# A change to a kernel

A Trainium2 kernel in raw Bass. Each change is traced through the code before it is run; then its result is given, and at the end why.

## The inputs

The reference program's inputs, by name, type and shape:

~~~text
L0_attn_x: float32 [8, 512, 512]
L0_attn_Wq: float32 [512, 1024]
L0_attn_Wk: float32 [512, 256]
L0_attn_Wv: float32 [512, 256]
L0_attn_Wo: float32 [1024, 512]
L0_attn_lambda_q1: float32 [32]
L0_attn_lambda_k1: float32 [32]
L0_attn_lambda_q2: float32 [32]
L0_attn_lambda_k2: float32 [32]
L0_attn_gn_w: float32 [1024]
L0_attn_gn_b: float32 [1024]
L0_ffn_gate_w: float32 [8, 512]
L0_ffn_w_gate: float32 [8, 512, 352]
L0_ffn_w_up: float32 [8, 512, 352]
L0_ffn_w_down: float32 [8, 352, 512]
~~~

## The kernel

This version passes the check below. Parts that the changes do not touch are left out, as marked.

~~~python
from contextlib import ExitStack
import math
import numpy as np
import concourse.bass as bass
from concourse import mybir
F32 = mybir.dt.float32
F32R = mybir.dt.float32r
BF16 = mybir.dt.bfloat16
I32 = mybir.dt.int32
U32 = mybir.dt.uint32
ALU = mybir.AluOpType
ACT = mybir.ActivationFunctionType
AX = mybir.AxisListType.X
P = 128
B, T, D = 8, 512, 512
H, KV, DH = 16, 4, 32
HD = 2 * DH
RK = H // KV
NT = T // P
DC = D // P
FC = H * HD // P
E, TOPK, I = 8, 2, 352
N = B * T
R = N + P
MT = (TOPK * N + E * (P - 1)) // P + 1
# ... lines 26 to 31 left out
UNITS = [(0, (0, 1)), (0, (2, 3)), (1, (0, 1)), (1, (2, 3))] + [(i, (h,)) for i in (2, 3) for h in range(RK)]
NU = len(UNITS)
UB = NU * KV
assert UB % 6 == 0
LAG_T, LAG_V = 3, 4
SEQ = [("q", 2), ("q", 3), ("k", 1), ("q", 4), ("q", 5), ("q", 6), ("q", 7), ("k", 0), ("q", 0), ("q", 1), ("v", 0), ("v", 1)]
PER = len(SEQ)
# ... lines 39 to 47 stand in the diff
for _i in range(NT):
    for _q in range(4):
        TAIL_PE[OP0 + 4 * _i + _q] = [("oproj", _i, _q)]
for _i in range(NT):
    TAIL_PE[OP0 + 19 + _i] = [("xT", _i)]
TAIL_PE[OP0 + 23] = [("logits", 0, 0)]
TAIL_PE[OP0 + 24] = [("logits", 0, 1)]
TAIL_PE[OP0 + 26] = [("rank", 0)]
TAIL_ORDER = [("ctxT", c) for c in range(FC)] + [("gn", 0)] + [("oproj", i) for i in range(NT)] \
    + [("xT", i) for i in range(NT)] + [("logits", 0), ("rank", 0)]
TAIL_N = len(TAIL_ORDER)
def layer_kernel(nc, x, xT_d, wT_d, wv_d, wo_d, lam_d, gnw_d, gnb_d, gate_d, wg_d, wu_d, wd_d,
                 rope_d, ident_d, identb_d, maskb_d, tri_d, avg_d, small_d, plan_d, out):
    x1_dram = nc.dram_tensor("x1_rows", [N, D], F32, kind="Internal").ap()
    xs_dram = nc.dram_tensor("expert_in_rows", [E * R, D], F32, kind="Internal").ap()
    ys_dram = nc.dram_tensor("expert_out_rows", [MT * P, D], F32, kind="Internal").ap()
    wsplit_dram = nc.dram_tensor("wqk_split", [P, NGRP, DC, 2, P], F32, kind="Internal").ap()
    xint_dram = nc.dram_tensor("xT_rows", [P, B, DC, T], F32, kind="Internal").ap()
# ... lines 66 to 96 left out
def attention_block(nc, x, xT_d, wT_d, wv_d, wo_d, lam_d, gnw_d, gnb_d, gate_d, rope_d,
                    ident_d, identb_d, maskb_d, tri_d, avg_d, small_d, x1_dram, xs_dram, wsplit_dram, xint_dram,
                    ident, ones, slots, wts, msum):
    with ExitStack() as ctx:
        def sb(name, shape, dt=F32):
            return ctx.enter_context(nc.sbuf_tensor(name, shape, dt))
        def pb(name, shape, dt=F32):
            return ctx.enter_context(nc.psum_tensor(name, shape, dt))
        def sem(name):
            return ctx.enter_context(nc.semaphore(name))
        wqk = [sb(f"wqk{r}", [P, DC, 2, P], F32R) for r in range(2)]
        wv = sb("wv", [P, DC, 2, KV * HD], F32R)
        wo = sb("wo", [P, FC, D])
        gate = sb("gate", [P, DC, E])
        rope_t = sb("rope_t", [P, 4, T])
# ... lines 112 to 118 left out
        lam_in = sb("lam_in", [P, 4, DH])
        lam_pr = sb("lam_pr", [P, 2, DH])
        lam_s = sb("lam_s", [P, 2])
        lam_e = sb("lam_e", [P, 2])
        neg_lam = sb("neg_lam", [P, 1])
        eps_t = sb("eps_t", [P, 1])
# ... lines 125 to 130 stand in the diff
        kT = [sb(f"kT{r}", [P, 2, T], F32R) for r in range(KV)]
        vnext = sb("vnext", [P, NT, KV * HD])
        vals = [sb(f"vals{r}", [P, NT, HD]) for r in range(KV)]
        neg_max = [sb(f"neg_max{r}", [P, 4]) for r in range(3)]
        sums = [sb(f"sums{r}", [P, NT, 2, RK]) for r in range(2)]
        rsum = [sb(f"rsum{r}", [P, NT, 2, RK]) for r in range(2)]
        rho = [sb(f"rho{r}", [P, NT, RK]) for r in range(2)]
        expd = [sb(f"expd{r}", [P, 1024]) for r in range(3)]
        mixed = [sb(f"mixed{r}", [P, 512]) for r in range(3)]
        probsT = [sb(f"probsT{r}", [P, 512]) for r in range(2)]
        ctxn = sb("ctxn", [P, NT, H * HD])
        ctxT = sb("ctxT", [P, FC, T])
# ... lines 143 to 152 left out
        x1 = sb("x1", [P, NT, D])
# ... lines 154 to 173 left out
        prep = pb("prep", [P, 512])
# ... lines 175 to 184 left out
        wh_ready = sem("wh_ready")
        wl_ready = sem("wl_ready")
        wsplit_early = sem("wsplit_early")
        wsplit_stored = sem("wsplit_stored")
# ... lines 189 to 195 stand in the diff
        lo_done = sem("lo_done")
        stacked = [sem(f"stacked{r}") for r in range(2)]
        scores_ready = sem("scores_ready")
        max_ready = sem("max_ready")
        exp_done = sem("exp_done")
        rsum_step = sem("rsum_step")
        rho_step = sem("rho_step")
        mix_ready = sem("mix_ready")
        pT_full = sem("pT_full")
# ... lines 205 to 224 left out
        scattered = sem("scattered")
# ... lines 226 to 228 left out
        def apart(e):
            e.sem_inc(waited, 1)
        def at_least(e, s, v):
            if not isinstance(v, int) or v > 0:
                e.wait_ge(s, v)
# ... lines 234 to 246 left out
        def fill_no(b, idx):
            return LEAD + PER * b + idx + 1
        def group_no(b, idx):
            return LEAD - 2 + NGRP * b + idx
        def half(b, idx):
            return (LEAD - 2 + idx) % 2
# ... lines 253 to 258 left out
        def tail_bank_free(e, b, *task):
            n = TAIL_ORDER.index(task)
            if n == 0:
                return
            before = TAIL_ORDER[n - 1]
            if before in ACT_TAIL:
                e.wait_ge(tail_act, b * len(ACT_TAIL) + ACT_TAIL.index(before) + 1)
            else:
                e.wait_ge(tail_dve, b * len(DVE_TAIL) + DVE_TAIL.index(before) + 1)
        def batches(eng, body, end):
            body(0, True, False)
            with eng.Fori(1, B - 1) as b:
                body(b, False, False)
            body(B - 1, False, True)
            end(B)
        def steps(b, first, last):
            for s in range(UB):
                yield s, s // NU, b * UB + s
        def lagged(b, s, lag, first):
# ... lines 278 to 286 stand in the diff
            sp.dma_start(x1[:], xT_d[:, 0]).then_inc(xT_in, 16)
            for i in range(3):
                sp.dma_start(raw_group(i), wT_d[:, i]).then_inc(wraw_in[min(i, 1)], 16)
            for dst, src in ((rope_t[:], rope_d), (lam_in[:], lam_d.unsqueeze(0).broadcast_to([P, 4, DH])),
                             (ident[:], ident_d), (identb[:], identb_d), (maskb[:], maskb_d)):
                sp.dma_start(dst, src).then_inc(consts_in, 16)
            sp.dma_start(raw_v, wv_d).then_inc(wraw_in[2], 16)
            for i in range(3, NGRP):
                sp.dma_start(raw_group(i), wT_d[:, i]).then_inc(wraw_in[3], 16)
# ... lines 296 to 301 stand in the diff
                for side, done in ((0, hi_done), (1, lo_done)):
                    sp.wait_ge(done, n + 1)
                    apart(sp)
                    for r in range(4):
                        if kind == "q":
# ... lines 307 to 311 left out
                        for k in blocks:
                            sp.dma_start(dst[k * DH:(k + 1) * DH, :].bitcast(F32),
                                         parts[r2][r * DH:(r + 1) * DH, side, :].bitcast(F32)).then_inc(stacked[r2], 16)
            for i, g in enumerate(HEAD[:LEAD - 2]):
                sp.wait_ge(wl_ready, i + 1)
# ... lines 317 to 322 stand in the diff
                sp.dma_start(wsplit_dram[:, SEQ.index(g)], HOME[g].bitcast(F32)).then_inc(wsplit_stored, 16)
            for b in range(1, B):
                sp.dma_start(xint_dram[:, b], xT_d[:, b]).then_inc(xint_in, 16)
            sp.wait_ge(wsplit_early, 16 * 2)
            sp.wait_ge(wsplit_stored, 16 * 8)
            def load_x(b):
                at_least(sp, x1_stored, 16 * b)
                apart(sp)
                at_least(sp, scattered, 16 * NT * TOPK * b)
                apart(sp)
                sp.dma_start(x1[:], x[b].rearrange("(i p) d -> p i d", p=P)).then_inc(x_in, 16)
            def store_x1(b):
                sp.wait_ge(x1_ready, NT * (b + 1))
                apart(sp)
                sp.dma_start(x1_dram[bass.ds(b * T, T), :].rearrange("(i p) d -> p i d", p=P), x1[:]) \
# ... lines 338 to 348 stand in the diff
                            sp.wait_ge(xint_in, 16 * (B - 1))
# ... lines 350 to 355 stand in the diff
                if not first:
                    store_x1(b - 1)
            def end(b):
                load_x(b - 1)
                store_x1(b - 1)
                sp.wait_ge(x1_stored, 16 * b)
# ... lines 362 to 424 stand in the diff
                if part == 0:
                    at_least(pe, prep_out, count - 1)
                if kind == "v":
                    here = slice((2 * j + part) * P, (2 * j + part + 1) * P)
                    o = prep[:, part * KV * HD:(part + 1) * KV * HD]
# ... lines 430 to 433 left out
                else:
                    for c in range(2 * part, 2 * part + 2):
                        nc.tensor.matmul(prep[:], w[:, c, 0, :], xh[:, c, :], start=(c == 0), stop=False)
                        nc.tensor.matmul(prep[:], w[:, c, 0, :], xl[:, c, :], start=False, stop=False)
                        mm = nc.tensor.matmul(prep[:], w[:, c, 1, :], xh[:, c, :], start=False, stop=(c == DC - 1))
                if part == 1:
                    mm.then_inc(prep_full, 1)
            def scores(b, s, u, kv):
                i, heads = UNITS[s % NU]
                if s % NU == 0:
                    idx = (-1, 1, 4, 6)[kv]
                    for k in (idx, idx - 1):
                        pe.wait_ge(stacked[half(b, k)], stack_total(b, k))
                at_least(pe, exp_done, u - 1)
                slot, w = (256, 256) if i < 2 else (512, P * (i + 1))
# ... lines 449 to 456 left out
            def transposes(sl, u):
                i, heads = UNITS[sl % NU]
                pe.wait_ge(mix_ready, u + 1)
# ... lines 460 to 465 left out
                mm.then_inc(pT_full, 1)
            def values(sl, u):
                i, heads = UNITS[sl % NU]
                kv = sl // NU
                pe.wait_ge(pT_out, u + 1)
                if sl % NU == 0:
                    pe.wait_ge(vals_ready, batch_reg[0] * KV + kv + 1)
                if heads[0] == 0:
                    at_least(pe, ctx_scaled, tiles_before(sl, u))
                for a, h in enumerate(heads):
                    for j in range(i + 1):
                        o = (a * (i + 1) + j) * P
                        mm = nc.tensor.matmul(O[:, h, :], probsT[sl % 2][:, o:o + P], vals[kv][:, j, :],
                                              start=(j == 0), stop=(j == i))
                mm.then_inc(ctx_full, 1)
# ... lines 481 to 488 left out
            def tail_task(b, task):
                kind = task[0]
                if kind == "ctxT":
                    c = task[1]
                    if c % (FC // KV) == 0:
                        pe.wait_ge(ctx_scaled, (b * KV + c // (FC // KV) + 1) * NT)
# ... lines 495 to 520 left out
                elif kind == "logits":
# ... lines 522 to 527 left out
                    if task[2] == 1:
                        mm.then_inc(tail_full, 1)
                else:
                    pe.wait_ge(member_ready, b + 1)
                    tail_bank_free(pe, b, *task)
# ... lines 533 to 537 left out
                        mm = nc.tensor.matmul(o, tri[:], member[:, i, :], start=False, stop=True)
                    mm.then_inc(tail_full, 1)
            def body(b, first, last):
                batch_reg[0] = b
                for s, kv, u in steps(b, first, last):
# ... lines 543 to 553 stand in the diff
                            pe.wait_ge(w_in[idx % 2], 16 * (b * (NGRP // 2) + idx // 2))
                        fill_part(*SEQ[idx], 0, wqk[idx % 2][:], fill_no(b, idx))
                    if not first:
                        for task in TAIL_PE.get(s, []):
                            tail_task(b - 1, task)
            def end(b):
                batch_reg[0] = b
                for s in range(LAG_V):
                    if s < LAG_T:
                        transposes(*lagged(b, s, LAG_T, False))
                    values(*lagged(b, s, LAG_V, False))
                for s in sorted(TAIL_PE):
                    for task in TAIL_PE[s]:
                        tail_task(b - 1, task)
            pe.wait_ge(xl_ready, 1)
            for i, (kind, j) in enumerate(HEAD):
                pe.wait_ge(wl_ready, min(i, LEAD - 2) + 1)
                for part in range(2):
                    fill_part(kind, j, part, HOME.get((kind, j)), i + 1)
# ... lines 573 to 575 left out
            batches(nc.tensor, body, end)
        @block.scalar
        def _(act):
            def take_v(j, count, before):
                act.wait_ge(prep_full, count)
                at_least(act, vals_ready, before)
                nc.scalar.activation(vnext[:, 2 * j:2 * j + 2, :].rearrange("p t f -> p (t f)"), prep[:], ACT.Copy) \
                  .then_inc(prep_out, 1)
            def exps(s, u):
                i, heads = UNITS[s % NU]
                kv = s // NU
                act.wait_ge(max_ready, u + 1)
                at_least(act, mix_ready, u - 2)
                slot, w = (256 if i < 2 else 512), P * (i + 1)
# ... lines 590 to 596 left out
            def take_probsT(sl, u):
                i, heads = UNITS[sl % NU]
                w = len(heads) * (i + 1) * P
                act.wait_ge(pT_full, u + 1)
                at_least(act, ctx_full, u - 1)
                nc.scalar.activation(probsT[sl % 2][:, 0:w], PTp[:, 0:w], ACT.Copy).then_inc(pT_out, 1)
            def tail_task(b, task):
                kind = task[0]
                if kind == "ctxT":
                    c = task[1]
                    act.wait_ge(tail_full, tail_count(b, *task))
                    nc.scalar.activation(ctxT[:, c, :], tail[:], ACT.Copy).then_inc(tail_act, 1)
                elif kind == "xT":
                    act.wait_ge(tail_full, tail_count(b, *task))
                    nc.scalar.activation(ctxT[:, task[1], :], tail[:], ACT.Copy).then_inc(tail_act, 1)
                elif kind == "gn":
                    act.wait_ge(gvar_ready, b + 1)
                    nc.scalar.activation(gsd[:], gvar[:], ACT.Sqrt, bias=eps_t[:, 0:1]).then_inc(gsd_ready, 1)
                elif kind == "ln":
                    act.wait_ge(mv_ready, b + 1)
                    nc.scalar.activation(xsd[:], mv[:, :, 1], ACT.Sqrt, bias=eps_t[:, 0:1]).then_inc(xsd_ready, 1)
                elif kind == "wt":
                    act.wait_ge(dl_ready, b + 1)
                    nc.scalar.activation(ed[:], dl[:], ACT.Exp).then_inc(ed_ready, 1)
# ... lines 621 to 623 left out
            mine = {s: list(v) for s, v in TAIL_PE.items()}
# ... lines 625 to 628 left out
            def body(b, first, last):
                for s, kv, u in steps(b, first, last):
                    if lagged(b, s, LAG_T, first):
                        take_probsT(*lagged(b, s, LAG_T, first))
# ... lines 633 to 639 stand in the diff
                        for task in mine.get(s, []):
                            tail_task(b - 1, task)
            def end(b):
                for s in range(LAG_T):
                    take_probsT(*lagged(b, s, LAG_T, False))
                for s in sorted(mine):
                    for task in mine[s]:
                        tail_task(b - 1, task)
            round_x(0, x1[:])
            for i, g in enumerate(WORDER):
                act.wait_ge(wraw_in[(0, 1, 1, 2)[i] if i < 4 else 3], 16 * ((1, 2, 2, 1)[i] if i < 4 else 7))
                if g == "v":
                    nc.scalar.activation(wv[:, :, 0, :], raw_v, ACT.Copy).then_inc(wh_ready, 1)
                    continue
# ... lines 654 to 657 left out
            for j in range(2):
                take_v(j, LEAD - 1 + j, 0)
            act.wait_ge(lam_step, 3)
            nc.scalar.activation(lam_e[:], lam_s[:], ACT.Exp).then_inc(lam_exp, 1)
            batches(nc.scalar, body, end)
        @block.vector
        def _(dve):
# ... lines 665 to 677 stand in the diff
                slot, w, k = (256 if i < 2 else 512), P * (i + 1), 2 * len(heads)
                v = S[s % 2][:, 0:k * slot].rearrange("p (k w) -> p k w", w=slot)[:, :, 0:w]
                nc.vector.tensor_reduce(neg_max[s % 3][:, 0:k], v, AX, ALU.max, negate=True).then_inc(max_ready, 1)
            def inverse_sums(sl, u):
                i, heads = UNITS[sl % NU]
                kv = sl // NU
                h0, nh = heads[0], len(heads)
                dve.wait_ge(exp_done, u + 1)
                L, Q = sums[kv % 2], rsum[kv % 2]
                nc.vector.reciprocal(Q[:, i, :, h0:h0 + nh], L[:, i, :, h0:h0 + nh]).then_inc(rsum_step, 1)
            def ratios(sl, u):
                i, heads = UNITS[sl % NU]
                kv = sl // NU
                h0, nh = heads[0], len(heads)
                L, Q, rr = sums[kv % 2], rsum[kv % 2], rho[kv % 2]
                dve.wait_ge(rsum_step, u + 1)
# ... lines 694 to 711 stand in the diff
                if heads[-1] != RK - 1:
                    return
                dve.wait_ge(ctx_full, u + 1)
                if i == 0 and not (isinstance(b, int) and b == 0):
                    dve.wait_ge(tail_full, tail_count(b - 1, "ctxT", (kv + 1) * (FC // KV) - 1))
                nc.vector.tensor_tensor(ctxn[:, i, kv * RK * HD:(kv + 1) * RK * HD].rearrange("p (h d) -> p h d", h=RK),
                                        O[:], rsum[kv % 2][:, i, 0, :].unsqueeze(2).broadcast_to([P, RK, HD]),
                                        ALU.mult).then_inc(ctx_scaled, 1)
            links = [0]
            LINKS = 21
            def link(b, ins):
                links[0] += 1
                ins.then_inc(t_step, 1)
                dve.wait_ge(t_step, b * LINKS + links[0])
            def tail_work(b, what, j):
                if what == "bn":
                    dve.wait_ge(tail_act, b * len(ACT_TAIL) + j + 1)
                    ins = nc.vector.bn_stats(out=bn[:, j, :], in_=ctxT[:, j, :])
# ... lines 730 to 732 left out
                elif what == "gstats":
                    for c in range(FC):
                        ins = nc.vector.bn_aggr(st[:, c, :], bn[:, c, :])
# ... lines 736 to 738 left out
                    nc.vector.tensor_tensor(st2[:, :, 1], st2[:, :, 1], st[:, :, 1], ALU.add).then_inc(st_ready, 1)
                elif what == "gvar":
                    dve.wait_ge(tail_full, tail_count(b, "gn", 0))
                    ins = nc.vector.tensor_copy(gst[:].rearrange("p c s -> p (c s)"), tail[:, 0:2 * FC])
                    ins.then_inc(tail_dve, 1)
                    dve.wait_ge(tail_dve, b * len(DVE_TAIL) + 1)
                    link(b, nc.vector.tensor_tensor(gvar[:], gst[:, :, 0], gst[:, :, 0], ALU.mult))
                    nc.vector.tensor_tensor(gvar[:], gst[:, :, 1], gvar[:], ALU.subtract).then_inc(gvar_ready, 1)
# ... lines 747 to 754 left out
                elif what == "norm":
                    ins = nc.vector.tensor_scalar(ctxT[:, j, :], ctxT[:, j, :], gsc[:, j:j + 1], gbi[:, j:j + 1],
                                                  ALU.mult, ALU.add)
                    if j == FC - 1:
                        ins.then_inc(norm_ready, 1)
                elif what == "resid":
# ... lines 761 to 763 left out
                    nc.vector.tensor_tensor(x1[:, j, :], tail[:], x1[:, j, :], ALU.add).then_inc(tail_dve, 1)
# ... lines 765 to 767 left out
                    ins = nc.vector.bn_aggr(mv[:, j, :], bx[:, j, :])
                    if j == NT - 1:
                        ins.then_inc(mv_ready, 1)
                elif what == "ln":
# ... lines 772 to 774 left out
                    nc.vector.tensor_scalar(x1[:, j, :], x1[:, j, :], mv[:, j, 0:1], xrs[:, j:j + 1],
                                            ALU.subtract, ALU.mult).then_inc(x1_ready, 1)
                elif what == "route":
# ... lines 778 to 781 left out
                    for i in range(NT):
                        ins = nc.vector.max(top[:, i, :], lg[:, i, :])
                    link(b, ins)
                    apart(dve)
                    for i in range(NT):
                        ins = nc.vector.max_index(topi[:, i, :], top[:, i, :], lg[:, i, :])
                    link(b, ins)
                    nc.vector.tensor_tensor(dl[:], top[:, :, 1], top[:, :, 0], ALU.subtract).then_inc(dl_ready, 1)
                    link(b, nc.vector.tensor_copy(topf[:], topi[:, :, 0:2]))
                    for k in range(TOPK):
                        ins = nc.vector.tensor_tensor(pick[:, k], small[:, 0], topf[:, :, k:k + 1].broadcast_to([P, NT, E]),
                                                      ALU.is_equal)
                    link(b, ins)
                    nc.vector.tensor_tensor(member[:], pick[:, 0], pick[:, 1], ALU.add).then_inc(member_ready, 1)
                elif what == "slots":
                    dve.wait_ge(tail_full, tail_count(b, "rank", 0))
                    nc.vector.tensor_tensor(rank[:].rearrange("p i e -> p (i e)"), tail[:, 0:NT * E],
                                            small[:, 1].rearrange("p i e -> p (i e)"), ALU.add).then_inc(tail_dve, 1)
# ... lines 800 to 809 left out
                    link(b, nc.vector.tensor_scalar(ed1[:], ed[:], 1.0, None, ALU.add))
                    link(b, nc.vector.reciprocal(wts[:, here, 0], ed1[:]))
                    nc.vector.tensor_tensor(wts[:, here, 1], ed[:], wts[:, here, 0], ALU.mult)
            mine = {c + 4: [("bn", c)] for c in range(FC)}
            mine[11] = mine.get(11, []) + [("gstats", 0)]
# ... lines 815 to 823 left out
            mine[OP0 + 26] = [("slots", 0)]
            def body(b, first, last):
                links[0] = 0
                for s, kv, u in steps(b, first, last):
# ... lines 828 to 843 stand in the diff
                        low_x(b + 1, xl[:].bitcast(F32))
                    if not first:
                        for what, j in mine.get(s, []):
                            tail_work(b - 1, what, j)
# ... lines 848 to 856 stand in the diff
                    for what, j in mine[s]:
                        tail_work(b - 1, what, j)
                assert links[0] == LINKS, links[0]
            def low_x(b, src):
                dve.wait_ge(xh_ready, b + 1)
                nc.vector.tensor_tensor(xl[:], src, xh[:].bitcast(F32), ALU.subtract).then_inc(xl_ready, 1)
# ... lines 863 to 865 left out
            low_x(0, x1[:])
            def low_w(i):
# ... lines 868 to 872 left out
                    raw, home = raw_group(RAW.index(g)), HOME[g]
                nc.vector.tensor_tensor(home[:, :, 1, :], raw, home[:, :, 0, :].bitcast(F32), ALU.subtract).then_inc(wl_ready, 1)
            for i in range(3):
                low_w(i)
            dve.wait_ge(consts_in, 16 * NCONST)
# ... lines 878 to 884 stand in the diff
            nc.vector.tensor_tensor(lam_pr[:], lv[:, :, 0], lv[:, :, 1], ALU.mult).then_inc(lam_step, 1)
            dve.wait_ge(lam_step, 2)
            nc.vector.tensor_reduce(lam_s[:], lam_pr[:], AX, ALU.add).then_inc(lam_step, 1)
            dve.wait_ge(lam_exp, 1)
            nc.vector.scalar_tensor_tensor(out=neg_lam[:], in0=lam_e[:, 1:2], scalar=-LAMBDA_INIT, in1=lam_e[:, 0:1],
                                           op0=ALU.add, op1=ALU.subtract).then_inc(lam_ready, 1)
            dve.wait_ge(lam_ready, 1)
            batches(nc.vector, body, end)
def plan_block(nc, plan_d, load_weights, xs_dram, ones, msum, slots, out_slots, exp_tab, row_tab):
    with ExitStack() as ctx:
        def sb(name, shape, dt=F32):
            return ctx.enter_context(nc.sbuf_tensor(name, shape, dt))
        def sem(name):
            return ctx.enter_context(nc.semaphore(name))
# ... lines 899 to 944 left out
        def _(dve):
            links = [0]
            def link(ins):
                links[0] += 1
                ins.then_inc(chain, 1)
# ... lines 950 to 962 left out
            for e in range(1, E):
                ins = nc.vector.tensor_scalar(hop[:, e - 1, :], sf[:], float(e * R), gap[:, e - 1:e], ALU.is_ge, ALU.mult)
# ... lines 965 to 983 left out
def expert_block(nc, wgu, wd, ew_in, load_weights, xs_dram, ys_dram, x1_dram, x_early, x_early_in, ident, exp_tab, row_tab):
    with ExitStack() as ctx:
        def sb(name, shape, dt=F32):
            return ctx.enter_context(nc.sbuf_tensor(name, shape, dt))
        def pb(name, shape):
            return ctx.enter_context(nc.psum_tensor(name, shape, F32))
        def sem(name):
            return ctx.enter_context(nc.semaphore(name))
# ... lines 992 to 1018 left out
        def _(sp):
            def load(k, r, wait):
# ... lines 1021 to 1023 left out
                sp.dma_start(xin[r][:], xs_dram[bass.ds(row, P), :]).then_inc(rows_in[r], 16)
# ... lines 1025 to 1031 left out
            with nc.sync.Fori(E - 1, E - 1 + EARLY) as m:
# ... lines 1033 to 1035 left out
                sp.dma_start(x_early[:, bass.ds(t, 1), :].rearrange("p a d -> p (a d)"),
                             x1_dram[bass.ds(t * P, P), :]).then_inc(x_early_in, 16)
# ... lines 1038 to 1041 left out
        def _(act):
# ... lines 1043 to 1052 left out
            def store(k, r):
                act.wait_ge(y_out, k + 1)
                act.dma_start(ys_dram[bass.ds(k * P, P), :], yo[r][:]).then_inc(y_stored[r], 16)
# ... lines 1056 to 1078 left out
        def _(pe):
            def expert(k):
                return nc.tensor.value_load(exp_tab[0:1, bass.ds(k, 1)], min_val=0, max_val=E - 1)
            def x_transpose(k, r):
                pe.wait_ge(rows_in[r], fills(k, r))
# ... lines 1084 to 1088 left out
            def fills(k, r):
                return 16 * (k // 2 + 1) if isinstance(k, int) else (k - r) * 8 + 16
            def gate_up(k, r, half, e):
# ... lines 1092 to 1101 left out
                mm.then_inc((g_full, gu_full)[half], 1)
# ... lines 1103 to 1118 left out
            def step(k, r, last=False):
                if not last:
                    e1 = expert(k + 1)
# ... lines 1122 to 1142 left out
        def _(dve):
            def hidden(k, r):
# ... lines 1145 to 1148 left out
                nc.vector.tensor_tensor(hid[r][:], U[r][:, 0:I], sg[r][:], ALU.mult).then_inc(hid_ready, 1)
# ... lines 1150 to 1176 left out
def combine_block(nc, x1_dram, ys_dram, slots, wts, x_early, x_early_in, out):
    NTT = N // P
    with ExitStack() as ctx:
        def sb(name, shape, dt=F32):
            return ctx.enter_context(nc.sbuf_tensor(name, shape, dt))
        def sem(name):
            return ctx.enter_context(nc.semaphore(name))
# ... lines 1184 to 1187 left out
        idx = [sb(f"cidx{r}", [P, TOPK], U32) for r in range(G)]
# ... lines 1189 to 1208 left out
        def apart(e):
            e.sem_inc(waited, 1)
# ... lines 1211 to 1214 left out
        def _(sp):
            with nc.sync.Fori(1, rounds) as m:
                for r in range(G):
                    t = m * G + r
                    sp.wait_ge(idx_ready, t + 1)
                    sp.dma_start(x_late[:, bass.ds(t - G, 1), :].rearrange("p a d -> p (a d)"),
                                 x1_dram[bass.ds(t * P, P), :]).then_inc(x_in[r], 16)
# ... lines 1222 to 1241 left out
        def _(act):
# ... lines 1243 to 1245 left out
            def normalise(t, r):
# ... lines 1247 to 1250 left out
                act.dma_start(out_f[bass.ds(t * P, P), :], res[r][:]).then_inc(stored[r], 16)
# ... lines 1252 to 1265 left out
        def _(dve):
# ... lines 1267 to 1269 left out
            def add_first(m, r):
# ... lines 1271 to 1278 left out
                nc.vector.scalar_tensor_tensor(out=res[r][:], in0=ya[r][:, 0, :], scalar=weights(t)[:, 0:1], in1=xr,
                                               op0=ALU.mult, op1=ALU.add).then_inc(first_added, 1)
            def add_second(t, r):
                dve.wait_ge(first_added, t + 1)
                nc.vector.scalar_tensor_tensor(out=res[r][:], in0=ya[r][:, 1, :], scalar=weights(t)[:, 1:2],
                                               in1=res[r][:], op0=ALU.mult, op1=ALU.add).then_inc(summed, 1)
# ... lines 1285 to 1294 left out
            def offset(t, r):
                dve.wait_ge(rs_ready, t + 1)
                nc.vector.scalar_tensor_tensor(out=nb[r][:], in0=mv[r][:, 0:1], scalar=-1.0, in1=rs[r][:],
                                               op0=ALU.mult, op1=ALU.mult).then_inc(nb_ready, 1)
            def step(m, r):
                t = m * G + r
                one, two = not isinstance(m, int) or r >= 1, not isinstance(m, int) or r >= 2
# ... lines 1302 to 1320 left out
def kernel(L0_attn_x, L0_attn_Wq, L0_attn_Wk, L0_attn_Wv, L0_attn_Wo, L0_attn_lambda_q1, L0_attn_lambda_k1,
# ... lines 1322 to 1326 left out
    def c(a):
        return np.ascontiguousarray(np.asarray(a))
    x = c(L0_attn_x)
    Wq, Wk = (c(a).reshape(DC, P, -1, P).transpose(1, 2, 0, 3) for a in (L0_attn_Wq, L0_attn_Wk))
    arrays = {
        "x": x,
        "xT": c(x.reshape(B, T, DC, P).transpose(3, 0, 2, 1)),
        "wT": c(np.stack([(Wq if g[0] == "q" else Wk)[:, g[1]] for g in HEAD[:3] + SEQ[:7]], axis=1)),
        "wv": c(c(L0_attn_Wv).reshape(DC, P, KV * HD).transpose(1, 0, 2)),
        "wo": c(c(L0_attn_Wo).reshape(FC, P, D).transpose(1, 0, 2)),
        "lam": c(np.stack([c(L0_attn_lambda_q1), c(L0_attn_lambda_k1), c(L0_attn_lambda_q2), c(L0_attn_lambda_k2)])),
        "gnw": c(c(L0_attn_gn_w).reshape(FC, P).T),
        "gnb": c(c(L0_attn_gn_b).reshape(FC, P).T),
        "gate": c(c(L0_ffn_gate_w).T.reshape(DC, P, E).transpose(1, 0, 2)),
        "wg": c(L0_ffn_w_gate),
        "wu": c(L0_ffn_w_up),
        "wd": c(L0_ffn_w_down),
    }
# ... lines 1345 to 1351 stand in the diff
    eye = np.eye(P, dtype=np.float32)
    arrays["ident"] = eye
    arrays["identb"] = eye.astype(ml_dtypes.bfloat16)
    arrays["maskb"] = np.where(np.arange(P)[None, :] > np.arange(P)[:, None], NEG, 0.0).astype(ml_dtypes.bfloat16)
    arrays["tri"] = (np.arange(P)[:, None] < np.arange(P)[None, :]).astype(np.float32)
    same = np.arange(P)[:, None] // HD == np.arange(P)[None, :] // HD
    arrays["avg"] = (same / HD).astype(np.float32)
    en = np.arange(E, dtype=np.float32)
    arrays["small"] = c(np.broadcast_to(np.stack([en, en * R])[None, :, None, :], (P, 2, NT, E)))
    region = en[None, :] * R + np.arange(P, dtype=np.float32)[:, None]
    incl = (np.arange(E)[None, :] <= np.arange(E)[:, None]).astype(np.float32).reshape(1, -1)
    kio = np.repeat(np.arange(MT, dtype=np.float32), E).reshape(1, -1)
    rest = np.concatenate([np.zeros((1, E), np.float32), incl, kio, kio], axis=1)
    arrays["plan"] = c(np.concatenate([region, np.broadcast_to(rest, (P, rest.shape[1]))], axis=1).astype(np.float32))
    nc = _bacc.Bacc("TRN2", target_bir_lowering=False, num_devices=1)
    names = ["x", "xT", "wT", "wv", "wo", "lam", "gnw", "gnb", "gate", "wg", "wu", "wd", "rope",
# ... lines 1368 to 1374 left out
~~~

## The check

Each version is built for the chip and then run in the instruction-level simulator with its race detector on. The run must end, and the outputs must be finite and agree with the reference within bounds. A version can fail by a data race, a semaphore race, a deadlock, NaN or inf, wrong values, a read of memory that it has not written, or a refusal by the build. The simulator fills memory that was never written with NaN and refuses most reads of bytes that still belong to an earlier tile. The race detector takes semaphore waits and drains, with what follows from them, as order. Queue order serves between TensorE's matmuls and transposes, except in the row-tile case below; on another engine it does not order a compute instruction's write after an earlier compute instruction's read, whatever the distance. It also counts as data races, when nothing orders them, two engines on one PSUM bank and 32-partition quadrant, reads included; two matmuls from different row tiles of one tiling mode into one bank and quadrant; and two Pool instructions in which different Q7 cores both read or both write the same 16 partitions, the cores being counted from each operand's start partition. A wait on an engine's compute instruction covers its earlier compute instructions. Most reads of SBUF or PSUM bytes last written under another tensor's name are refused, padding included.

## Change 1, to the kernel above

~~~diff
--- before.py
+++ after.py
@@ -39,9 +39,10 @@
 NGRP = PER - 2
 HEAD = [("k", 0), ("q", 0), ("q", 1), ("v", 0), ("v", 1)]
 LEAD = len(HEAD)
-STARTS = {0: {1: 0, 4: 1}, 1: {0: 2, 2: 3, 4: 4}, 2: {0: 5, 2: 6}, 3: {0: 7, 2: 8, 4: 9, 6: 10, 8: 11}}
+STARTS = {0: 0, 4: 1, 8: 2, 12: 3, 16: 4, 24: 5, 27: 6, 33: 7, 36: 8, 39: 9, 42: 10, 44: 11}
+THIS_BATCH = 7
 GROUP_BYTES = 256
-X_ROUND, X_LOW = 2 * NU + 7, 2 * NU + 8
+X_ROUND, X_LOW = 31, 32
 TAIL_PE = {c + 3: [("ctxT", c)] for c in range(FC)}
 TAIL_PE[13] = [("gn", 0)]
 OP0 = 20
@@ -125,6 +126,7 @@
         xh = sb("xh", [P, DC, T], F32R)
         xl = sb("xl", [P, DC, T], F32R)
         turned = sb("turned", [P, T])
+        crossed = sb("crossed", [P, T])
         swapped = sb("swapped", [P, T])
         parts = [sb(f"parts{r}", [P, 2, T], F32R) for r in range(2)]
         qT = [sb(f"qT{r}", [P, 2 * RK, T], F32R) for r in range(2)]
@@ -189,7 +191,7 @@
         w_in = [sem(f"wqk_in{r}") for r in range(2)]
         prep_full = sem("prep_full")
         prep_out = sem("prep_out")
-        rope_step = sem("rope_step")
+        swapped_in = sem("swapped_in")
         rope_done = sem("rope_done")
         vals_ready = sem("vals_ready")
         hi_done = sem("hi_done")
@@ -278,9 +280,9 @@
             if first and s < lag:
                 return None
             return (s - lag) % UB, b * UB + s - lag
-        def fills(s, kv, last, lag):
-            for start, idx in STARTS[kv].items():
-                if start == s % NU - lag and not (last and kv == KV - 1):
+        def fills(s, last, lag):
+            for start, idx in STARTS.items():
+                if start == s - lag and not (last and idx >= THIS_BATCH):
                     yield idx
         @block.sync
         def _(sp):
@@ -296,6 +298,12 @@
             for dst, src in ((avg[:], avg_d), (tri[:], tri_d), (gnw[:], gnw_d), (gnb[:], gnb_d), (small[:], small_d),
                              (gate[:], gate_d), (wo[:], wo_d)):
                 sp.dma_start(dst, src).then_inc(consts_in, 16)
+            def swap(n, fill):
+                sp.wait_ge(prep_out, fill)
+                apart(sp)
+                at, to = (t[:].rearrange("(a two) t -> a two t", two=2) for t in (crossed, swapped))
+                for k in range(2):
+                    sp.dma_start(to[:, k, :], at[:, 1 - k, :]).then_inc(swapped_in, 16)
             def spread(b, idx, kind, j, n, r2, free):
                 at_least(sp, scores_ready, free)
                 apart(sp)
@@ -317,6 +325,7 @@
                 sp.dma_start(wsplit_dram[:, SEQ.index(g)], HOME[g].bitcast(F32)) \
                   .then_inc(wsplit_early if i < 2 else wsplit_stored, 16)
             for i, (kind, j) in enumerate(HEAD[:LEAD - 2]):
+                swap(i, i + 1)
                 spread(0, i, kind, j, i, i % 2, 0)
             for g in SEQ[:7]:
                 sp.wait_ge(wl_ready, WORDER.index(g) + 1)
@@ -338,11 +347,11 @@
                   .then_inc(x1_stored, 16)
             def body(b, first, last):
                 for idx, (kind, j) in enumerate(SEQ[:NGRP]):
-                    if last and idx >= 7:
+                    if last and idx >= THIS_BATCH:
                         continue
                     sp.wait_ge(prep_full, fill_no(b, idx))
                     apart(sp)
-                    if not (last and idx + 2 >= 7):
+                    if not (last and idx + 2 >= THIS_BATCH):
                         sp.dma_start(wqk[idx % 2][:].bitcast(F32), wsplit_dram[:, (idx + 2) % NGRP]).then_inc(w_in[idx % 2], 16)
                     if idx == 6 and not last:
                         if first:
@@ -350,6 +359,7 @@
                         sp.dma_start(xl[:].bitcast(F32), xint_dram[:, b + 1]).then_inc(xT_in, 16)
                     kv_of = 0 if idx < 2 else 1 if idx < 5 else 2 if idx < 7 else 3
                     free = (b * KV + kv_of) * NU if kind == "q" else (b * KV + (0 if j == 1 else 2)) * NU
+                    swap(group_no(b, idx), fill_no(b, idx))
                     spread(b, idx, kind, j, group_no(b, idx), half(b, idx), free)
                     if idx == 1 and not first:
                         load_x(b - 1)
@@ -362,63 +372,71 @@
             batches(nc.sync, body, end)
         @block.gpsimd
         def _(pool):
-            def rope(n, fill, kind):
-                sin = rope_t[:, 1 if kind == "q" else 3, :]
-                pool.wait_ge(prep_out, fill)
-                nc.gpsimd.tensor_tensor(swapped[:], swapped[:], sin, ALU.mult).then_inc(rope_step, 1)
-                pool.wait_ge(rope_step, n + 1)
-                nc.gpsimd.tensor_tensor(turned[:], turned[:], swapped[:], ALU.add).then_inc(rope_done, 1)
-            def low_part(n, r2):
-                pool.wait_ge(hi_done, n + 1)
-                nc.gpsimd.tensor_tensor(parts[r2][:, 1, :], turned[:], parts[r2][:, 0, :].bitcast(F32),
-                                        ALU.subtract).then_inc(lo_done, 1)
             def take_vals(n, kv):
                 if not (isinstance(n, int) and n < KV):
                     pool.wait_ge(ctx_full, (n - KV + 1) * NU)
                 apart(pool)
                 nc.gpsimd.tensor_copy(vals[kv][:], vnext[:, :, kv * HD:(kv + 1) * HD]).then_inc(vals_ready, 1)
-            def scatter(b):
-                for i in range(NT):
-                    for k in range(TOPK):
-                        nc.gpsimd.indirect_dma_start(
-                            xs_dram, bass.IndirectOffsetOnAxis(ap=idx[:, i, k:k + 1], axis=0), x1[:, i, :], None,
-                        ).then_inc(scattered, 16)
+            def mix(sl, u):
+                i, heads = UNITS[sl % NU]
+                rr = rho[sl // NU % 2]
+                slot, w = (256 if i < 2 else 512), P * (i + 1)
+                pool.wait_ge(rho_step, u + 1)
+                at_least(pool, pT_full, u - 2)
+                apart(pool)
+                for a, h in enumerate(heads):
+                    e1 = expd[sl % 3][:, 2 * a * slot:2 * a * slot + w]
+                    e2 = expd[sl % 3][:, (2 * a + 1) * slot:(2 * a + 1) * slot + w]
+                    ins = nc.gpsimd.scalar_tensor_tensor(out=mixed[sl % 3][:, a * 256:a * 256 + w], in0=e2,
+                                                         scalar=rr[:, i, h:h + 1], in1=e1, op0=ALU.mult, op1=ALU.add)
+                ins.then_inc(mix_ready, 1)
             idx = sb("idx", [P, NT, TOPK], U32)
             idx_copied = sem("idx_copied")
-            def body(b, first, last):
-                for idx, (kind, j) in enumerate(SEQ[:NGRP]):
-                    if last and idx >= 7:
-                        continue
-                    n = group_no(b, idx)
-                    rope(n, fill_no(b, idx), kind)
-                    low_part(n, half(b, idx))
-                    if idx == 0 and not first:
-                        take_vals(b * KV + KV - 1, KV - 1)
-                if not last:
-                    pool.wait_ge(prep_out, fill_no(b, PER - 1))
-                    for kv in range(KV - 1):
-                        take_vals((b + 1) * KV + kv, kv)
-                if not first:
-                    send(b - 1)
-            def send(b):
+            def take_slots(b):
                 pool.wait_ge(slots_ready, b + 1)
                 apart(pool)
                 nc.gpsimd.tensor_copy(idx[:], slots[:, bass.ds(b * NT, NT), :]).then_inc(idx_copied, 1)
                 pool.wait_ge(idx_copied, b + 1)
                 pool.wait_ge(x1_ready, NT * (b + 1))
                 apart(pool)
-                scatter(b)
+            def scatter(i, k):
+                nc.gpsimd.indirect_dma_start(
+                    xs_dram, bass.IndirectOffsetOnAxis(ap=idx[:, i, k:k + 1], axis=0), x1[:, i, :], None,
+                ).then_inc(scattered, 16)
+            def body(b, first, second, last):
+                for s, kv, u in steps(b, first, last):
+                    if lagged(b, s, 1, first):
+                        mix(*lagged(b, s, 1, first))
+                    if not first and not second:
+                        if s == 0:
+                            take_slots(b - 2)
+                        if s < NT * TOPK:
+                            scatter(s // TOPK, s % TOPK)
+                    if s == LAG_V + 1 and not first:
+                        take_vals(b * KV + KV - 1, KV - 1)
+                    if s >= UB - 2 and not last:
+                        pool.wait_ge(prep_out, fill_no(b, PER - 1))
+                        for k in range(KV - 1):
+                            if s == UB - 2 + k // 2:
+                                take_vals((b + 1) * KV + k, k)
             def end(b):
-                send(b - 1)
+                mix(*lagged(b, 0, 1, False))
+                for n in (b - 2, b - 1):
+                    take_slots(n)
+                    for i in range(NT):
+                        for k in range(TOPK):
+                            scatter(i, k)
                 pool.wait_ge(scattered, 16 * b * NT * TOPK)
             pool.wait_ge(consts_in, 16 * NCONST)
-            for i in range(LEAD - 2):
-                rope(i, i + 1, HEAD[i][0])
-                low_part(i, i % 2)
             pool.wait_ge(prep_out, LEAD)
             for kv in range(KV):
                 take_vals(kv, kv)
-            batches(nc.gpsimd, body, end)
+            body(0, True, False, False)
+            body(1, False, True, False)
+            with nc.gpsimd.Fori(2, B - 1) as b:
+                body(b, False, False, False)
+            body(B - 1, False, False, True)
+            end(B)
         @block.tensor
         def _(pe):
             def fill_part(kind, j, part, w, count):
@@ -543,11 +561,11 @@
                     scores(b, s, u, kv)
                     if lagged(b, s, LAG_T, first):
                         transposes(*lagged(b, s, LAG_T, first))
-                    for idx in fills(s, kv, last, 1):
+                    for idx in fills(s, last, 1):
                         fill_part(*SEQ[idx], 1, wqk[idx % 2][:], fill_no(b, idx))
                     if lagged(b, s, LAG_V, first):
                         values(*lagged(b, s, LAG_V, first))
-                    for idx in fills(s, kv, last, 0):
+                    for idx in fills(s, last, 0):
                         if idx == 7:
                             pe.wait_ge(xl_ready, b + 2)
                         if SEQ[idx][0] != "v" and not (first and idx < 2):
@@ -633,7 +651,7 @@
                     exps(s, u)
                     if s == X_ROUND and not last:
                         round_x(b + 1, xl[:].bitcast(F32))
-                    for idx in fills(s, kv, last, 1):
+                    for idx in fills(s, last, 1):
                         if SEQ[idx][0] == "v":
                             take_v(SEQ[idx][1], fill_no(b, idx), (b + 1) * KV)
                     if not first:
@@ -665,13 +683,21 @@
             def rotate(n, fill, kind):
                 dve.wait_ge(prep_full, fill)
                 at_least(dve, lo_done, n)
-                cos = rope_t[:, 0 if kind == "q" else 2, :]
-                nc.vector.tensor_tensor(turned[:], prep[:], cos, ALU.mult)
-                nc.vector.stream_shuffle(swapped[:], prep[:], [i ^ 1 for i in range(32)]).then_inc(prep_out, 1)
-            def high_part(n, r2, before):
+                cos, sin = (0, 1) if kind == "q" else (2, 3)
+                nc.vector.tensor_tensor(turned[:], prep[:], rope_t[:, cos, :], ALU.mult)
+                nc.vector.tensor_tensor(crossed[:], prep[:], rope_t[:, sin, :], ALU.mult).then_inc(prep_out, 1)
+            def add_swapped(n):
+                dve.wait_ge(swapped_in, 32 * (n + 1))
+                nc.vector.tensor_tensor(turned[:], turned[:], swapped[:], ALU.add).then_inc(rope_done, 1)
+            def high_part(n, r2, total):
+                at_least(dve, stacked[r2], total)
+                apart(dve)
                 dve.wait_ge(rope_done, n + 1)
-                at_least(dve, stacked[r2], before)
                 nc.vector.tensor_copy(parts[r2][:, 0, :], turned[:]).then_inc(hi_done, 1)
+            def low_part(n, r2):
+                dve.wait_ge(hi_done, n + 1)
+                nc.vector.tensor_tensor(parts[r2][:, 1, :], turned[:], parts[r2][:, 0, :].bitcast(F32),
+                                        ALU.subtract).then_inc(lo_done, 1)
             def maxes(s, u):
                 i, heads = UNITS[s % NU]
                 dve.wait_ge(scores_ready, u + 1)
@@ -694,18 +720,6 @@
                 nc.vector.scalar_tensor_tensor(out=rr[:, i, h0:h0 + nh], in0=L[:, i, 0, h0:h0 + nh],
                                                scalar=neg_lam[:, 0:1], in1=Q[:, i, 1, h0:h0 + nh],
                                                op0=ALU.mult, op1=ALU.mult).then_inc(rho_step, 1)
-            def mix(sl, u):
-                i, heads = UNITS[sl % NU]
-                rr = rho[sl // NU % 2]
-                slot, w = (256 if i < 2 else 512), P * (i + 1)
-                dve.wait_ge(rho_step, u + 1)
-                at_least(dve, pT_full, u - 2)
-                for a, h in enumerate(heads):
-                    e1 = expd[sl % 3][:, 2 * a * slot:2 * a * slot + w]
-                    e2 = expd[sl % 3][:, (2 * a + 1) * slot:(2 * a + 1) * slot + w]
-                    ins = nc.vector.scalar_tensor_tensor(out=mixed[sl % 3][:, a * 256:a * 256 + w], in0=e2,
-                                                         scalar=rr[:, i, h:h + 1], in1=e1, op0=ALU.mult, op1=ALU.add)
-                ins.then_inc(mix_ready, 1)
             def scale_out(b, sl, u):
                 i, heads = UNITS[sl % NU]
                 kv = sl // NU
@@ -828,16 +842,20 @@
                     if lagged(b, s, LAG_V + 1, first):
                         scale_out(b if s > LAG_V else b - 1, *lagged(b, s, LAG_V + 1, first))
                     maxes(s, u)
-                    for idx in fills(s, kv, last, 3):
+                    for idx in fills(s, last, 3):
                         if SEQ[idx][0] != "v":
                             high_part(group_no(b, idx), half(b, idx), stack_total(b, idx) - GROUP_BYTES)
                     if lagged(b, s, 1, first):
                         inverse_sums(*lagged(b, s, 1, first))
-                    if lagged(b, s, 2, first):
-                        mix(*lagged(b, s, 2, first))
                     if lagged(b, s, 1, first):
                         ratios(*lagged(b, s, 1, first))
-                    for idx in fills(s, kv, last, 1):
+                    for idx in fills(s, last, 2):
+                        if SEQ[idx][0] != "v":
+                            add_swapped(group_no(b, idx))
+                    for idx in fills(s, last, 3):
+                        if SEQ[idx][0] != "v":
+                            low_part(group_no(b, idx), half(b, idx))
+                    for idx in fills(s, last, 1):
                         if SEQ[idx][0] != "v":
                             rotate(group_no(b, idx), fill_no(b, idx), SEQ[idx][0])
                     if s == X_LOW and not last:
@@ -848,9 +866,7 @@
             def end(b):
                 links[0] = 0
                 inverse_sums(*lagged(b, 0, 1, False))
-                mix(*lagged(b, 0, 2, False))
                 ratios(*lagged(b, 0, 1, False))
-                mix(*lagged(b, 1, 2, False))
                 for s in range(LAG_V + 1):
                     scale_out(b - 1, *lagged(b, s, LAG_V + 1, False))
                 for s in sorted(mine):
@@ -878,7 +894,9 @@
             for i in range(LEAD - 2):
                 rotate(i, i + 1, HEAD[i][0])
                 low_w(3 + i)
+                add_swapped(i)
                 high_part(i, i % 2, GROUP_BYTES * (i // 2))
+                low_part(i, i % 2)
             for i in range(6, len(WORDER)):
                 low_w(i)
             lv = lam_in[:].rearrange("p (c two) d -> p c two d", two=2)
@@ -1345,7 +1363,7 @@
     inv = (np.float32(1.0) / np.power(np.float32(10000.0), np.arange(0, DH, 2, dtype=np.float32) / np.float32(DH))).astype(np.float32)
     fr = (np.arange(T, dtype=np.float32)[:, None] * inv[None, :]).astype(np.float32)
     ang = np.repeat(fr.astype(np.float64).T, 2, axis=0)
-    sign = np.where(np.arange(DH) % 2 == 0, -1.0, 1.0)[:, None]
+    sign = np.where(np.arange(DH) % 2 == 0, 1.0, -1.0)[:, None]
     cs, sn = np.cos(ang), sign * np.sin(ang)
     tables = np.stack([cs / math.sqrt(DH), sn / math.sqrt(DH), cs, sn], axis=1)
     arrays["rope"] = c(np.tile(tables, (P // DH, 1, 1)).astype(np.float32))
~~~

### Trace

1. The diff in order.
- Constants: `STARTS` becomes one map over the 48 steps of a batch (NU = 12, UB = 48). `THIS_BATCH = 7` is new, and X_ROUND/X_LOW stay 31/32.
- SBUF: `crossed` is added (2 KiB per partition). Semaphore `rope_step` gives way to `swapped_in`.
- `fills` uses the flat step.
- SP: `swap` moves `crossed` to `swapped` by two DMAs, called before each `spread`.
- Pool: loses rope and low_part, gains `mix`, and scatters two batches late, spread over steps.
- DVE: `rotate` makes two products, and `add_swapped` and `low_part` are added.
- Host: the sine sign is flipped.

2. Values. The old form was prep[i]·cos[i] + prep[i^1]·sin[i]. The new form takes `crossed[i^1]` = prep[i^1]·sin'[i^1]. The angle is repeated by pairs, so sin' at an odd row must equal the old even row, which had sign −1. The new sign is −1 at odd rows and +1 at even, so the values agree. With k = 0, even rows of `swapped` receive odd rows of `crossed`; k = 1 does the reverse. All 128 rows are written.

3. Legality. In `swap` the integer index drops the `two` dim, leaving [64, 512] with the partition step in dim 0. The Trainium skill's DMA page warns of partition steps in later dims, and there is none here. Each product in `rotate` has one PSUM input and one SBUF input. `mix` on Pool has only SBUF operands, so the ban on GpSimd in PSUM is kept. The skill does not name scalar_tensor_tensor for Pool; nothing printed refuses it. Every `mix` operand starts at partition 0, so each Q7 core keeps its own 16 partitions.

4. Can `rotate` overwrite `crossed` or `turned` too early? `at_least(dve, lo_done, n)` waits for `low_part(n-1)`, the last reader of `turned`. Earlier on DVE, `add_swapped(n-1)` waited `swapped_in` 32·n, so both DMAs reading `crossed` are complete. Each swap adds 2·16, and the next swap cannot be issued until the next rotate, so no early increments of a later pair can fill the count.

5. Can the next `swap` overwrite `swapped` while it is read? Swap n+1 waits `prep_out`, raised by rotate n+1, which waited `lo_done` ≥ n+1. `low_part(n)` follows `add_swapped(n)`, and that wait covers earlier DVE instructions. In the first products, `turned` has no increment of its own, but the `crossed` product's `prep_out` covers it and reaches DVE through SP and `swapped_in`.

6. Counts. HEAD groups are n = 0, 1, 2; `group_no(b,0)` = 3 + 10b. SP calls swap in that order, and in the last batch both sides skip idx ≥ 7. `prep_out` is raised by DVE and ACT, but each fill waits `prep_out` count−1, so the increments are ordered.

7. DVE per fill: rotate at start+1, add at +2, high then low at +3. The q/k starts are at least 3 apart (24, 27, 33, 36, 39). For 24 and 27, low is at step 27 and the next rotate at 28. `high_part` keeps its wait on `stacked`, and `low_part` follows it on DVE, so both halves of `parts[r2]` are free.

8. Need dates. kv 1 scores begin at step 12 and need idx 0 and 1 (starts 0, 4). kv 2 at 24 needs idx 3 and 4 (12, 16), idx 2 being in the same parity count as 4. kv 3 at 36 needs idx 5 and 6 (24, 27). The next batch needs idx 8 and 9 (36, 39). `free` asks for 12 scores at idx 3, 24 at idx 5, 24 at idx 7, 36 at idx 8: all are issued by the start steps. The buffers are therefore neither overwritten early nor awaited in a cycle.

9. x for the next batch: SP loads `xl` after prep_full of idx 6 (step 28), ACT rounds at 31, DVE lowers at 32, and PE waits `xl_ready` at 33, the start of idx 7. This is consistent. The body of `round_x` is left out.

10. `mix` moved. Its waits `rho_step` u+1 and `pT_full` u−2 go with it. `rho_step` implies exp_done through `inverse_sums` and `rsum_step`. `mixed[sl%3]` was last read by transposes u−3, giving `pT_full` u−2. `expd[sl%3]` is rewritten after `mix_ready` u−2 in `exps`.

11. What did DVE lose with those waits? `rho`, `rsum` and `sums` are reused 24 units later. DVE's `inverse_sums(u+24)` waits exp_done, whose `exps` waited `mix_ready` u+22, whose Pool instruction waited `rho_step` u+22. Thus Pool's read of `rho` and DVE's own earlier reads are ordered transitively. `neg_max` is covered by the exp_done wait of the prior step.

12. Mix deadlock check: in step s Pool does unit s−1. PE transposes unit s−3, and ACT needs the mix of unit s−3. Both lag Pool. In `end` the sole remaining unit, 47, is mixed before any slot wait.

13. Delayed scatters. Body 2 takes batch 0, body 7 takes batch 5, `end` takes 6 and 7: all eight. `load_x(b-1)` needs 128·(b−1) scattered, meaning batches 0..b−2, and Pool issues b−2 in steps 0..7 of that same body. Could SP's stall at idx 1 stop Pool? Pool step 7 needs DVE ratios of unit 6; DVE first needs SP's swap for idx 2 at step 10. PE's idx 2 weights were requested at SP's idx 0. There is no cycle.

14. Does `take_slots` overwrite `idx` while an older scatter reads it? slots_ready for batch n follows that batch's residual, which adds into the x1 brought by `load_x(n)`, which waited for all n earlier batches' scatters. The residual's own wait is left out (lines 761 to 763), but that data path is unchanged. In `end`, `load_x(7)` waits 128·7, so the scatters of batch 6 finish before batch 7's copy. x1 is likewise held until scattered.

15. Values. ACT's last take_v is at step 45; Pool takes kv 0, 1 at 46 and kv 2 at 47, and kv 3 at next step 5, after PE's values(47) at step 3. vals_ready reaches 4(b+1) before the next take_v at 43, and PE needs it only from steps 4, 16, 28 and 40.

16. Startup: DVE lowers three groups, then rotates. SP's three wl_ready waits are met before swap(0), so add_swapped(0) ends. HOME and raw locations are left out; `crossed` is a fresh tensor and the only new write on Pool is `mixed`, a role DVE had. The visible large tensors come to near 190 KiB plus small ones, so 2 KiB looks to fit under about 208 KiB; the exact sum cannot be formed.

17. Weighing: no fault was followed to a failure. The riskiest new access is the DMA swap through `crossed` and `swapped`; `at_least(dve, lo_done, n)` with `dve.wait_ge(swapped_in, 32 * (n + 1))` closes it. The residual risk lies in the Pool form of the instruction and in unseen lines. The forecast is a pass.

Verdict before the run: it passes the check (chance of passing: 80 in 100).

### Result

The version was refused by the build.

~~~text
AssertionError: Cannot rearrange SBTensorHandle or PSumTensorHandle across different partitions
  line 287, in attention_block: @block.sync
  line 328, in _: swap(i, i + 1)
  line 304, in swap: at, to = (t[:].rearrange("(a two) t -> a two t", two=2) for t in (crossed, swapped))
  line 304, in <genexpr>: at, to = (t[:].rearrange("(a two) t -> a two t", two=2) for t in (crossed, swapped))
~~~

## Why change 1 failed

Another version passed the same check. Against the failing version (the hunks that bear on the fault; 7 others are left out):

~~~diff
--- before.py
+++ after.py
@@ -301,9 +301,8 @@
             def swap(n, fill):
                 sp.wait_ge(prep_out, fill)
                 apart(sp)
-                at, to = (t[:].rearrange("(a two) t -> a two t", two=2) for t in (crossed, swapped))
                 for k in range(2):
-                    sp.dma_start(to[:, k, :], at[:, 1 - k, :]).then_inc(swapped_in, 16)
+                    sp.dma_start(swapped[k:P:2, :], crossed[1 - k:P:2, :]).then_inc(swapped_in, 16)
             def spread(b, idx, kind, j, n, r2, free):
                 at_least(sp, scores_ready, free)
                 apart(sp)
~~~

The cause is in `swap`: `at, to = (t[:].rearrange("(a two) t -> a two t", two=2) for t in (crossed, swapped))`. Both tensors are SBUF tensors of shape [128, 512], so the pattern splits the partition dimension into 64 × 2. The rule comes from the message: an SBuf or PSUM tensor cannot be rearranged "across different partitions". The generator reaches `crossed` first, in the startup call `swap(i, i + 1)` with i = 0, while the `@block.sync` body is being traced. The assertion fires in `rearrange`, so neither `to[:, k, :]` nor `at[:, 1 - k, :]` is ever formed, and it does not matter that the integer index would leave only [64, 512].

Hunk 1 of the repair drops that line and slices instead: `swapped[k:P:2, :]` and `crossed[1 - k:P:2, :]`. For k = 0 the 64 even rows receive the 64 odd rows, and k = 1 does the reverse. The bytes, the two DMAs and the 32 increments per swap are the same as intended. The refused view is gone, so this is a cure.

The Trainium skill's DMA page says that an SBUF view such as `(k p) f -> p k f` builds and runs but mis-addresses; here the message shows a refusal already at the view.

On a chip. The build refuses this version, so no program exists and nothing reaches a chip.

The trace in hindsight. Step 3 went wrong: "In `swap` the integer index drops the `two` dim, leaving [64, 512] with the partition step in dim 0." It judged the access pattern left after indexing and took for granted that the intermediate view could be built. That view, [64, 2, 512], steps one partition in its second dimension, the very form the cited DMA page warns about. Step 3 dismissed the warning with "there is none here".

The printed code gave a hint, though not the rule. Its partition-splitting patterns, such as `"(i p) d -> p i d"` on `x1_dram`, act on DRAM. Its SBUF and PSUM rearranges, such as `"p (k w) -> p k w"`, keep `p` whole, and `spread` reaches partitions by slicing with `dst[k * DH:(k + 1) * DH, :]`.

Step 3 also passed the Pool `scalar_tensor_tensor` because "nothing printed refuses it", which rests on the absence of a rule. The build stopped before that could be shown; the form is not run, and the kernel before the change, which passes, has `mix` on DVE.

To carry over. When a change adds a `rearrange` on an SBUF or PSUM tensor, check the view itself before any index narrows it: a pattern that splits the partition dimension is refused here, while in a DMA on an SBUF tensor, as in `swap`, a strided slice such as `t[k:P:2, :]` reaches the same rows.
